# A change to a kernel

A Trainium2 kernel in Tile for eight cores. Each change is traced through the code before it is run; then its result is given, and at the end why.

## The inputs

From the reference program:

~~~python
kernel_name = 'mk_flamingo_gated_d1_seqx_r4_6f3e2f'
~~~

The reference program's inputs, by name, type and shape, before any split over the cores:

~~~text
x: bfloat16 [4, 512, 512]
ctx_512: bfloat16 [4, 64, 128]
g_xattn: bfloat16 [1]
g_ffn: bfloat16 [1]
L0_xattn_Wq: bfloat16 [2048, 512]
L0_xattn_w_kc_q: bfloat16 [16, 128, 384]
L0_xattn_w_kc_kv: bfloat16 [16, 128, 128]
L0_xattn_W_qr: bfloat16 [16, 384, 64]
L0_xattn_W_kr: bfloat16 [16, 128, 64]
L0_xattn_Wo: bfloat16 [512, 2048]
L0_ffn_gate_w: bfloat16 [2048, 512]
L0_ffn_gate_b: bfloat16 [2048]
L0_ffn_val_w: bfloat16 [2048, 512]
L0_ffn_val_b: bfloat16 [2048]
L0_ffn_out_w: bfloat16 [512, 2048]
L0_ffn_out_b: bfloat16 [512]
~~~

## The kernel

This version passes the check below.

~~~python
import numpy as np
from concourse import mybir
import concourse.bass as bass
ALL = ("core_a", "core_b", "hbm")
ALU = mybir.AluOpType
AF = mybir.ActivationFunctionType
AX = mybir.AxisListType
BF = mybir.dt.bfloat16
F16 = mybir.dt.float16
F32 = mybir.dt.float32
def input_shard_spec():
    return {
        "x": (("core_a", "core_b"), "hbm", None),
        "L0_xattn_Wq": (ALL, None),
        "L0_xattn_w_kc_q": (ALL, None, None),
        "L0_xattn_w_kc_kv": (ALL, None, None),
        "L0_xattn_W_qr": (ALL, None, None),
        "L0_xattn_W_kr": (ALL, None, None),
        "L0_xattn_Wo": (None, ALL),
        "L0_ffn_gate_w": (ALL, None),
        "L0_ffn_val_w": (ALL, None),
        "L0_ffn_out_w": (None, ALL),
    }
def _rope():
    D, L = 128, 64
    inv = (1.0 / (np.float32(10000.0) ** (np.arange(0, D, 2, dtype=np.float32) / np.float32(D)))).astype(np.float32)
    fr = np.arange(L, dtype=np.float32)[:, None] * inv[None, :]
    sin = np.repeat(np.sin(fr), 2, axis=-1).astype(np.float32)
    cos = np.repeat(np.cos(fr), 2, axis=-1).astype(np.float32)
    sinT = sin.T.copy()
    sinT[: D // 2] *= -1.0
    return np.ascontiguousarray(np.concatenate([cos.T, sinT], axis=1), dtype=np.float32)
def kernel(tc, ins, outs):
    nc = tc.nc
    out = outs[0]
    x_d = ins["x"][0]
    V, S, P, T = nc.vector, nc.scalar, nc.gpsimd, nc.tensor
    rope_d = nc.inline_tensor(_rope(), name="rope_tab")
    with tc.sbuf_pool(name="sb", bufs=1) as sb, tc.psum_pool(name="ps", bufs=1) as pp:
        def t(shape, dt, name, tag=None, bufs=1):
            return sb.tile(shape, dt, name=name, tag=tag or name, bufs=bufs)
        def mm(name, shape=(128, 512), dt=F32):
            return pp.tile(list(shape), dt, name=name, tag="mm", bufs=6)
        def tr(name, dt=BF):
            return pp.tile([128, 1024], dt, name=name, tag="tr", bufs=2)
        sums_r = t([128, 8, 3], F32, "sums_r")
        g_r = t([128, 8, 4, 2, 64], F16, "g_r")
        v_r = t([128, 8, 512], F16, "v_r")
        gv_r = [t([128, 8, 2, 4, 64], BF, f"gv_r{i}") for i in range(4)]
        o_r = [t([128, 8, 512], BF, f"o_r{i}") for i in range(2)]
        y_r = [t([128, 8, 512], BF, "y_r0"), t([128, 8, 256], BF, "y_r1"), t([128, 8, 256], BF, "y_r2")]
        S.preload_act_table(AF.Exp)
        wkcq = t([128, 2, 384], BF, "wkcq")
        nc.sync.dma_start(out=wkcq[:], in_=ins["L0_xattn_w_kc_q"].rearrange("h k q -> k h q"))
        wqr = t([128, 2, 3, 64], BF, "wqr")
        S.dma_start(out=wqr[:], in_=ins["L0_xattn_W_qr"].rearrange("h (p j) r -> p h j r", j=3))
        ctx = t([128, 2, 128], BF, "ctx")
        nc.sync.dma_start(out=ctx[:], in_=ins["ctx_512"].rearrange("(a b) l d -> (b l) a d", b=2))
        rope = t([128, 2, 64], F32, "rope")
        S.dma_start(out=rope[:], in_=rope_d[:, :].rearrange("p (a l) -> p a l", a=2))
        wkr = t([128, 2, 64], BF, "wkr")
        nc.sync.dma_start(out=wkr[:], in_=ins["L0_xattn_W_kr"].rearrange("h d r -> d h r"))
        wq = t([128, 2, 512], BF, "wq")
        nc.sync.dma_start(out=wq[:], in_=ins["L0_xattn_Wq"].rearrange("(h k) c -> k h c", k=128))
        gw = t([128, 2, 512], BF, "gw")
        vw = t([128, 2, 512], BF, "vw")
        ow = t([128, 4, 256], BF, "ow")
        nc.sync.dma_start(out=gw[:], in_=ins["L0_ffn_gate_w"].rearrange("(a p) c -> p a c", p=128))
        nc.sync.dma_start(out=vw[:], in_=ins["L0_ffn_val_w"].rearrange("(a p) c -> p a c", p=128))
        nc.sync.dma_start(out=ow[:], in_=ins["L0_ffn_out_w"].rearrange("(j p) h -> p j h", p=128))
        x = t([128, 2, 512], BF, "x")
        nc.sync.dma_start(out=x[:], in_=x_d.rearrange("(a p) c -> p a c", p=128))
        wkv = t([128, 2, 128], BF, "wkv")
        nc.sync.dma_start(out=wkv[:], in_=ins["L0_xattn_w_kc_kv"].rearrange("h k d -> k h d"))
        gts = t([128, 2], BF, "gts")
        nc.sync.dma_start(out=gts[:, 0:1], in_=ins["g_xattn"][:].unsqueeze(0).to_broadcast([128, 1]))
        nc.sync.dma_start(out=gts[:, 1:2], in_=ins["g_ffn"][:].unsqueeze(0).to_broadcast([128, 1]))
        wo = t([128, 4, 256], BF, "wo")
        nc.sync.dma_start(out=wo[:], in_=ins["L0_xattn_Wo"].rearrange("(j p) h -> p j h", p=128))
        bias = t([34, 2048], BF, "bias")
        nc.sync.dma_start(out=bias[0:2, :], in_=ins["L0_ffn_gate_b"][:].unsqueeze(0).to_broadcast([2, 2048]))
        nc.sync.dma_start(out=bias[32:34, :], in_=ins["L0_ffn_val_b"][:].unsqueeze(0).to_broadcast([2, 2048]))
        ob = t([128, 512], BF, "ob")
        nc.sync.dma_start(out=ob[:], in_=ins["L0_ffn_out_b"][:].unsqueeze(0).to_broadcast([128, 512]))
        ident = t([128, 128], BF, "ident")
        V.memset(ident[:], 0.0)
        P.affine_select(ident[:], ident[:], pattern=[[-1, 128]], compare_op=ALU.not_equal, fill=1.0, base=0, channel_multiplier=1)
        ident16 = t([128, 128], F16, "ident16")
        ones = t([128, 128], F32, "ones")
        V.memset(ones[:], 1.0)
        cst = t([128, 2], F32, "cst")
        V.memset(cst[:, 0:1], 0.5)
        V.memset(cst[:, 1:2], -0.5)
        bsrc = [t([128, 64], BF, f"bsrc{i}") for i in range(2)]
        for b in bsrc:
            V.memset(b[:], 0.0)
        tg = t([128, 2], F32, "tg")
        shared = [sums_r[:], g_r[:], v_r[:], *[g[:] for g in gv_r], *[o[:] for o in o_r], *[y[:] for y in y_r]]
        with tc.collective(replica_groups=[list(range(8))], shared_outs=shared, sems=12) as cc, \
                tc.manual_schedule(engines={mybir.EngineType.Pool, mybir.EngineType.PE, mybir.EngineType.DVE, mybir.EngineType.Activation}):
            nsem = iter(cc.sems)
            def bcast(dst, src, **kw):
                sem = next(nsem)
                inc = cc.remote_dma_broadcast_einops(dst, src, remote_sem=sem, **kw)
                cc.wait_inc(sem, inc, acquire=[dst])
            def copy(eng, dst, src):
                (eng.copy if eng is S else eng.tensor_copy)(dst, src)
            wkcqT = t([128, 2, 3, 128], BF, "wkcqT")
            for h in range(2):
                pt = tr(f"pt_kcq{h}")
                for j in range(3):
                    T.transpose(pt[:, j * 128:(j + 1) * 128], wkcq[:, h].rearrange("p (q j) -> p j q", j=3)[:, j, :], ident[:])
                copy(V if h else S, wkcqT[:, h].rearrange("p a b -> p (a b)"), pt[:, 0:384])
            pk = pp.tile([128, 1024], BF, name="pt_ctx", tag="mm", bufs=6)
            for a in range(2):
                T.transpose(pk[:, a * 128:(a + 1) * 128], ctx[:, a, :], ident[:])
                T.transpose(pk[0:64, 256 + a * 128:256 + (a + 1) * 128], ctx[:, a, 64:128], ident[:])
                T.transpose(pk[64:128, 256 + a * 128:256 + (a + 1) * 128], ctx[:, a, 0:64], ident[:])
            r1 = t([128, 4, 64], F32, "r1")
            r2 = t([128, 4, 64], F32, "r2")
            kvT = t([128, 4, 64], F16, "kvT")
            V.tensor_tensor(r1[:], pk[:, 0:256].rearrange("p (b l) -> p b l", b=4), rope[:, 0].unsqueeze(1).to_broadcast([128, 4, 64]), op=ALU.mult)
            V.tensor_tensor(r2[:], pk[:, 256:512].rearrange("p (b l) -> p b l", b=4), rope[:, 1].unsqueeze(1).to_broadcast([128, 4, 64]), op=ALU.mult)
            V.tensor_tensor(kvT[:], r1[:], r2[:], op=ALU.add)
            kv2 = kvT[:].rearrange("p b l -> p (b l)")
            pa = mm("pa")
            for h in range(2):
                for j in range(3):
                    T.matmul(pa[h * 64:(h + 1) * 64, 0:128], wqr[:, h, j, :], wkcqT[:, h, j, :], start=j == 0, stop=j == 2)
            aT = t([128, 128], F16, "aT")
            S.copy(aT[:], pa[:, 0:128])
            pkr = mm("pkr")
            T.matmul(pkr[:, 0:256], wkr[:].rearrange("p h r -> p (h r)"), kv2, start=True, stop=True)
            krT = t([128, 256], F16, "krT")
            V.tensor_copy(krT[:], pkr[:, 0:256])
            nT = t([128, 2, 256], F16, "nT")
            for h in range(2):
                pn = mm(f"pn{h}")
                T.matmul(pn[:, 0:256], aT[h * 64:(h + 1) * 64, :], krT[h * 64:(h + 1) * 64, :], start=True, stop=True)
                copy(V if h else S, nT[:, h], pn[:, 0:256])
            gs = t([128, 4, 2, 4, 2, 64], F16, "gs", tag="big0")
            for c in range(4):
                pg = mm(f"pg{c}", (128, 2, 4, 64))
                for h in range(2):
                    T.matmul(pg[:, h].rearrange("p b l -> p (b l)"), wq[:, h, c * 128:(c + 1) * 128], nT[:, h], start=True, stop=True)
                copy(V if c % 2 else S, gs[:, :, 0, c], pg[:].rearrange("p h b l -> p b h l"))
                if c % 2:
                    V.tensor_copy(gs[:, :, 1, c - 1:c + 1], gs[:, :, 0, c - 1:c + 1])
            bcast(g_r[:].rearrange("p r c h l -> p r (c h l)"), gs[:].rearrange("p b u c h l -> p (b u) (c h l)"), rearrange="R p S f -> S p R f")
            part = t([128, 3], F32, "part")
            V.tensor_reduce(part[:, 0:1], gw[:], axis=AX.XY, op=ALU.add, apply_absolute_value=True)
            junk = t([128, 1024], BF, "junk")
            S.activation(junk[:], vw[:].rearrange("p a c -> p (a c)"), AF.Abs, accum_out=part[:, 1:2])
            S.activation(junk[:], ow[:].rearrange("p a c -> p (a c)"), AF.Abs, accum_out=part[:, 2:3])
            pw = tr("pt_kv")
            for h in range(2):
                T.transpose(pw[:, h * 128:(h + 1) * 128], wkv[:, h, :], ident[:])
            po = tr("pt_wo")
            for h in range(2):
                for j in range(4):
                    k = h * 512 + j * 128
                    T.transpose(po[:, k:k + 128], wo[:, j, h * 128:(h + 1) * 128], ident[:])
            sp = mm("sp")
            T.matmul(sp[:, 0:3], ones[:], part[:], start=True, stop=True)
            sums = t([128, 3], F32, "sums")
            S.copy(sums[:], sp[:, 0:3])
            bcast(sums_r[:], sums[:], repeat="R p f -> S p R f")
            xns, sts = [], []
            for i in range(2):
                st = t([128, 6], F32, f"st1_{i}")
                mv = t([128, 2], F32, f"mv1_{i}")
                rs = t([128, 1], F32, f"rs1_{i}")
                V.bn_stats(st[:], x[:, i])
                V.bn_aggr(mv[:], st[:])
                V.tensor_scalar(rs[:], mv[:, 1:2], 1e-5, None, op0=ALU.add)
                P.tensor_tensor(rs[:], rs[:], cst[:, 1:2], op=ALU.pow)
                sts.append((mv, rs))
            V.tensor_copy(ident16[:], ident[:])
            wkvT = t([128, 2, 128], BF, "wkvT")
            S.copy(wkvT[:].rearrange("p h k -> p (h k)"), pw[:, 0:256])
            uT = t([128, 2, 256], F16, "uT")
            pu = mm("pu", (128, 2, 256))
            for h in range(2):
                T.matmul(pu[:, h], wkvT[:, h], kv2, start=True, stop=True)
            woT = t([128, 2, 512], BF, "woT")
            V.tensor_copy(woT[:, 1], po[:, 512:1024])
            S.copy(uT[:], pu[:])
            S.copy(woT[:, 0], po[:, 0:512])
            S.activation(tg[:], gts[:], AF.Tanh)
            for i in range(2):
                xn = t([128, 512], F16, f"xn{i}")
                V.tensor_scalar(xn[:], x[:, i], sts[i][0][:, 0:1], sts[i][1][:], op0=ALU.subtract, op1=ALU.mult)
                xns.append(xn)
            vs = t([128, 4, 2, 512], F16, "vs", tag="big1")
            pvs = []
            for b in range(4):
                pv = mm(f"pv{b}")
                for h in range(2):
                    T.matmul(pv[h * 64:(h + 1) * 64, :], uT[:, h, b * 64:(b + 1) * 64], woT[:, h], start=True, stop=True)
                pvs.append(pv)
            xnT = t([128, 4, 256], F16, "xnT")
            for i in range(2):
                px = tr(f"pt_x{i}", dt=F16)
                for c in range(4):
                    T.transpose(px[:, c * 128:(c + 1) * 128], xns[i][:, c * 128:(c + 1) * 128], ident16[:])
                copy(V, xnT[:, :, i * 128:(i + 1) * 128], px[:, 0:512].rearrange("p (c q) -> p c q", c=4))
            for b in range(4):
                if b % 2:
                    V.tensor_scalar(vs[:, b, 0], pvs[b][:], tg[:, 0:1], None, op0=ALU.mult)
                    V.tensor_copy(vs[:, b - 1:b + 1, 1], vs[:, b - 1:b + 1, 0])
                else:
                    S.activation(vs[:, b, 0], pvs[b][:], AF.Copy, scale=tg[:, 0:1])
            bcast(v_r[:], vs[:].rearrange("p b u c -> p (b u) c"), rearrange="R p S f -> S p R f")
            tot = t([128, 3], F32, "tot")
            V.tensor_reduce(tot[:], sums_r[:].rearrange("p r f -> p f r"), axis=AX.X, op=ALU.add)
            gam = t([128, 3], F32, "gam")
            V.tensor_scalar(gam[:], tot[:], 1.0 / (2048 * 512), 1e-5, op0=ALU.mult, op1=ALU.max)
            rg = t([128, 3], F32, "rg")
            V.reciprocal(rg[:], gam[:])
            gvs = t([128, 4, 2, 4, 64], BF, "gvs")
            os_ = t([128, 2, 512], BF, "os")
            qt = [t([128, 1024], BF, f"q{w}") for w in range(3)]
            def quant(w):
                src, q = (gw, vw, ow)[w], qt[w]
                V.tensor_scalar(q[:], src[:].rearrange("p a c -> p (a c)"), rg[:, w:w + 1], 192.0, op0=ALU.mult, op1=ALU.add)
                V.tensor_scalar(q[:], q[:], 191.0, 193.0, op0=ALU.max, op1=ALU.min)
            def qtr(w, a):
                pq = tr(f"pt_q{w}{a}")
                for c in range(4):
                    T.transpose(pq[:, c * 128:(c + 1) * 128], qt[w][:, a * 512 + c * 128:a * 512 + (c + 1) * 128], ident[:])
                return pq
            def qev(w, a, pq, eng):
                dst = gvs[:, 2 * a:2 * a + 2, w].rearrange("p i c k -> p c i k")
                srcp = pq[:, 0:512].rearrange("p (c i k) -> p c i k", c=4, i=2)
                if eng is V:
                    V.tensor_scalar(dst, srcp, -192.0, None, op0=ALU.add)
                else:
                    S.activation(dst, srcp, AF.Copy, bias=-192.0)
            def gvsend(i):
                bcast(gv_r[i][:].rearrange("p r w c k -> p r (w c k)"), gvs[:, i].rearrange("p w c k -> p (w c k)"), repeat="R p f -> S p R f")
            attn = [t([128, 1024], F16, f"attn{i}") for i in range(2)]
            sm = [t([128, 4, 16], F32, f"sm{i}") for i in range(2)]
            aTt = [t([128, 8, 128], F16, f"attnT{i}") for i in range(2)]
            ps, es, ds, pzs = {}, {}, {}, {}
            x1 = [t([128, 512], F32, f"x1_{i}") for i in range(2)]
            ks = [t([128, 8], F32, f"k_{i}") for i in range(2)]
            sxs = [t([128, 2], F32, f"sx{i}") for i in range(2)]
            xqT = [t([128, 4, 128], BF, f"xqT{i}") for i in range(2)]
            bT = [t([64, 128], BF, f"bT{i}") for i in range(2)]
            def hsl(hf):
                return slice(hf * 8, hf * 8 + 8)
            def v8(ap):
                return ap.rearrange("p (h k) -> p h k", h=8)
            def score(i, hf):
                p = ps[i, hf] = mm(f"s{i}{hf}")
                for c in range(4):
                    T.matmul(p[:], xnT[:, c, i * 128:(i + 1) * 128], g_r[:, 4 * hf:4 * hf + 4, c], start=c == 0, stop=c == 3)
            def rmax(i, hf):
                V.tensor_reduce(sm[i][:, 0, hsl(hf)], v8(ps[i, hf][:]), axis=AX.X, op=ALU.max, negate=(hf == 0))
            def sub(i):
                ds[i] = t([128, 512], F32, f"d{i}")
                V.tensor_tensor(v8(ds[i][:]), v8(ps[i, 1][:]), sm[i][:, 0, hsl(1)].unsqueeze(2).to_broadcast([128, 8, 64]), op=ALU.subtract)
            def exp(i, hf):
                e = es[i, hf] = t([128, 512], F16, f"e{i}{hf}")
                if hf == 0:
                    for h in range(8):
                        S.activation(e[:, h * 64:(h + 1) * 64], ps[i, 0][:, h * 64:(h + 1) * 64], AF.Exp, bias=sm[i][:, 0, h:h + 1], accum_out=sm[i][:, 1, h:h + 1])
                else:
                    S.activation(e[:], ds[i][:], AF.Exp)
            def norm(i, hf):
                ev = v8(es[i, hf][:])
                if hf:
                    V.tensor_reduce(sm[i][:, 1, hsl(1)], ev, axis=AX.X, op=ALU.add)
                V.reciprocal(sm[i][:, 2, hsl(hf)], sm[i][:, 1, hsl(hf)])
                V.tensor_tensor(v8(attn[i][:, hf * 512:(hf + 1) * 512]), ev, sm[i][:, 2, hsl(hf)].unsqueeze(2).to_broadcast([128, 8, 64]), op=ALU.mult)
            def attnT(i, hf, pt2):
                for r in range(4 * hf, 4 * hf + 4):
                    T.transpose(pt2[:, r * 128:(r + 1) * 128], attn[i][:, r * 128:(r + 1) * 128], ident16[:])
            def attnTev(i, hf, pt2, eng):
                copy(eng, aTt[i][:, 4 * hf:4 * hf + 4].rearrange("p a b -> p (a b)"), pt2[:, hf * 512:(hf + 1) * 512])
            def av(i):
                pz = pzs[i] = mm(f"pz{i}")
                T.matmul(pz[:], ident[:], x[:, i], start=True, stop=False)
                for r in range(8):
                    T.matmul(pz[:], aTt[i][:, r], v_r[:, r], start=False, stop=r == 7)
            def x1ev(i):
                S.activation(x1[i][:], pzs[i][:], AF.Copy, accum_out=ks[i][:, 0:1])
            xqs = {}
            def ln2(i):
                k_, pz = ks[i], pzs[i]
                V.tensor_reduce(k_[:, 1:2], pz[:], axis=AX.X, op=ALU.max)
                V.tensor_reduce(k_[:, 2:3], pz[:], axis=AX.X, op=ALU.min)
                V.tensor_scalar(k_[:, 0:1], k_[:, 0:1], -1.0 / 512.0, None, op0=ALU.mult)
                V.tensor_scalar(k_[:, 3:4], k_[:, 2:3], k_[:, 0:1], -1.0, op0=ALU.add, op1=ALU.mult)
                V.scalar_tensor_tensor(k_[:, 4:5], k_[:, 1:2], k_[:, 0:1], k_[:, 3:4], op0=ALU.add, op1=ALU.max)
                V.tensor_scalar(k_[:, 4:5], k_[:, 4:5], 3.1622776e-8, 1.0 / 127.0, op0=ALU.max, op1=ALU.mult)
                V.reciprocal(k_[:, 5:6], k_[:, 4:5])
                V.tensor_scalar(k_[:, 6:7], k_[:, 0:1], k_[:, 5:6], 1536.0, op0=ALU.mult, op1=ALU.add)
                xqs[i] = t([128, 512], F16, f"xq{i}")
                V.tensor_scalar(xqs[i][:], x1[i][:], k_[:, 5:6], k_[:, 6:7], op0=ALU.mult, op1=ALU.add)
            def xqtr(i):
                pxq = tr(f"pt_xq{i}", dt=F16)
                for c in range(4):
                    T.transpose(pxq[:, c * 128:(c + 1) * 128], xqs[i][:, c * 128:(c + 1) * 128], ident16[:])
                V.tensor_scalar(xqT[i][:].rearrange("p c q -> p (c q)"), pxq[:, 0:512], -1536.0, None, op0=ALU.add)
            sds = [t([128, 2], F32, f"sd{i}") for i in range(2)]
            def var(i):
                st = t([128, 6], F32, f"st2_{i}")
                mv = t([128, 2], F32, f"mv2_{i}")
                V.bn_stats(st[:], x1[i][:])
                V.bn_aggr(mv[:], st[:])
                V.tensor_scalar(sds[i][:, 0:1], mv[:, 1:2], 1e-5, None, op0=ALU.add)
                P.tensor_tensor(sds[i][:, 1:2], sds[i][:, 0:1], cst[:, 1:2], op=ALU.pow)
            def scales(i):
                V.tensor_scalar(sxs[i][:], gam[:, 0:2], ks[i][:, 4:5], sds[i][:, 1:2], op0=ALU.mult, op1=ALU.mult)
                isx = t([128, 2], F32, f"isx{i}")
                V.reciprocal(isx[:], sxs[i][:])
                bv = bsrc[i][:].rearrange("p (w q) -> p w q", w=2)
                V.tensor_copy(bv[:, :, 0], isx[:])
                V.tensor_tensor(bv[:, :, 1], isx[:], bv[:, :, 0], op=ALU.subtract)
            def btr(i):
                pb = tr(f"pt_b{i}")
                T.transpose(pb[0:64, 0:128], bsrc[i][:], ident[:])
                V.tensor_copy(bT[i][:], pb[0:64, 0:128])
            hs_ = [t([128, 8, 4, 64], F32, f"h{i}", tag=f"big{i}") for i in range(2)]
            ams = [t([128, 8], F32, f"am{i}") for i in range(2)]
            bsl = bias[:].rearrange("q (r i k) -> q r i k", r=8, i=4)
            pgv = {}
            def ffn(i, ch):
                pgv[i, ch] = (mm(f"fg{i}{ch}"), mm(f"fv{i}{ch}"))
                for w, pw_ in enumerate(pgv[i, ch]):
                    for c in range(4):
                        T.matmul(pw_[:], xqT[i][:, c], gv_r[ch][:, :, w, c], start=c == 0, stop=False)
            def ffnb(i, ch):
                pg, pv = pgv[i, ch]
                T.matmul(pg[:], bT[i][0:2, :], bsl[0:2, :, ch], start=False, stop=True)
                T.matmul(pv[:], bT[i][32:34, :], bsl[32:34, :, ch], start=False, stop=True)
            def act(i, ch):
                pg, pv = pgv[i, ch]
                sg = t([128, 512], F32, f"sg{i}{ch}", tag="sg", bufs=3)
                S.activation(sg[:], pg[:], AF.Silu, scale=sxs[i][:, 0:1])
                hv = hs_[i][:, :, ch]
                V.scalar_tensor_tensor(hv, pv[:].rearrange("p (r k) -> p r k", r=8), sxs[i][:, 1:2], sg[:].rearrange("p (r k) -> p r k", r=8), op0=ALU.mult, op1=ALU.mult)
                V.tensor_reduce(ams[i][:, ch:ch + 1], hv, axis=AX.XY, op=ALU.max, apply_absolute_value=True)
            hq = [t([128, 2048], F16, f"hq{i}") for i in range(2)]
            def hquant(i):
                am = ams[i]
                V.tensor_reduce(am[:, 4:5], am[:, 0:4], axis=AX.X, op=ALU.max)
                V.tensor_scalar(am[:, 4:5], am[:, 4:5], 1e-5, 1.0 / 127.0, op0=ALU.max, op1=ALU.mult)
                V.reciprocal(am[:, 5:6], am[:, 4:5])
                hf_ = hs_[i][:].rearrange("p r i k -> p (r i k)")
                for q in range(4):
                    sl = slice(q * 512, (q + 1) * 512)
                    if q % 2:
                        S.activation(hq[i][:, sl], hf_[:, sl], AF.Copy, scale=am[:, 5:6], bias=1536.0)
                    else:
                        V.tensor_scalar(hq[i][:, sl], hf_[:, sl], am[:, 5:6], 1536.0, op0=ALU.mult, op1=ALU.add)
                V.tensor_scalar(am[:, 6:7], am[:, 4:5], gam[:, 2:3], tg[:, 1:2], op0=ALU.mult, op1=ALU.mult)
            hT = [t([128, 16, 128], BF, f"hT{i}") for i in range(2)]
            def htr(i, q):
                ph = tr(f"pt_h{i}{q}", dt=F16)
                for j in range(4):
                    T.transpose(ph[:, j * 128:(j + 1) * 128], hq[i][:, (q * 4 + j) * 128:(q * 4 + j + 1) * 128], ident16[:])
                dst = hT[i][:, q * 4:q * 4 + 4].rearrange("p a b -> p (a b)")
                if q % 2:
                    S.activation(dst, ph[:, 0:512], AF.Copy, bias=-1536.0)
                else:
                    V.tensor_scalar(dst, ph[:, 0:512], -1536.0, None, op0=ALU.add)
            quant(0)
            quant(1)
            pq0 = qtr(0, 0)
            pq1 = qtr(1, 0)
            qev(0, 0, pq0, S)
            qev(1, 0, pq1, V)
            gvsend(0)
            gvsend(1)
            score(0, 0)
            score(0, 1)
            rmax(0, 0)
            exp(0, 0)
            rmax(0, 1)
            sub(0)
            exp(0, 1)
            score(1, 0)
            score(1, 1)
            pq0 = qtr(0, 1)
            pq1 = qtr(1, 1)
            rmax(1, 0)
            qev(0, 1, pq0, S)
            qev(1, 1, pq1, S)
            gvsend(2)
            gvsend(3)
            pt2 = tr("pt_a0", dt=F16)
            norm(0, 0)
            attnT(0, 0, pt2)
            norm(0, 1)
            attnTev(0, 0, pt2, V)
            attnT(0, 1, pt2)
            attnTev(0, 1, pt2, V)
            av(0)
            exp(1, 0)
            rmax(1, 1)
            sub(1)
            x1ev(0)
            norm(1, 0)
            exp(1, 1)
            S.preload_act_table(AF.Silu)
            ln2(0)
            xqtr(0)
            pt2 = tr("pt_a1", dt=F16)
            attnT(1, 0, pt2)
            norm(1, 1)
            attnTev(1, 0, pt2, S)
            attnT(1, 1, pt2)
            attnTev(1, 1, pt2, V)
            var(0)
            ffn(0, 0)
            av(1)
            x1ev(1)
            quant(2)
            scales(0)
            btr(0)
            ffnb(0, 0)
            act(0, 0)
            ffn(0, 1)
            ffnb(0, 1)
            ln2(1)
            xqtr(1)
            act(0, 1)
            var(1)
            for a in range(2):
                pq = tr(f"pt_o{a}")
                for j in range(4):
                    T.transpose(pq[:, j * 128:(j + 1) * 128], qt[2][:, j * 256 + a * 128:j * 256 + (a + 1) * 128], ident[:])
                if a:
                    V.tensor_scalar(os_[:, a], pq[:, 0:512], -192.0, None, op0=ALU.add)
                else:
                    S.activation(os_[:, a], pq[:, 0:512], AF.Copy, bias=-192.0)
                bcast(o_r[a][:], os_[:, a], repeat="R p f -> S p R f")
            ffn(0, 2)
            ffnb(0, 2)
            scales(1)
            act(0, 2)
            btr(1)
            ffn(0, 3)
            ffnb(0, 3)
            act(0, 3)
            hquant(0)
            tob = t([128, 512], F32, "tob")
            P.tensor_scalar(tob[:], ob[:], tg[:, 1:2], 0.0, op0=ALU.mult, op1=ALU.add)
            for i in range(2):
                P.tensor_tensor(x1[i][:], x1[i][:], tob[:], op=ALU.add)
            ffn(1, 0)
            ffnb(1, 0)
            act(1, 0)
            htr(0, 0)
            htr(0, 1)
            ffn(1, 1)
            ffnb(1, 1)
            act(1, 1)
            htr(0, 2)
            htr(0, 3)
            for ch in (2, 3):
                ffn(1, ch)
                ffnb(1, ch)
                act(1, ch)
            hquant(1)
            ov = out[:].flatten_outer_dims().rearrange("(r t p) c -> t p r c", r=8, t=2)
            def fin(i, p, n, py):
                cs = slice(p * 512 // n, (p + 1) * 512 // n)
                y = t([128, 512 // n], BF, f"y{i}{p}")
                V.scalar_tensor_tensor(y[:], py[:, cs], ams[i][:, 6:7], x1[i][:, cs], op0=ALU.mult, op1=ALU.add)
                yr = y_r[i + p]
                bcast(yr[:], y[:], repeat="R p f -> S p R f")
                nc.sync.dma_start(out=ov[i][:, :, cs], in_=yr[:])
            py = mm("py0")
            for k in range(16):
                T.matmul(py[:], hT[0][:, k], o_r[k % 2][:, k // 2], start=k == 0, stop=k == 15)
            fin(0, 0, 1, py)
            py = mm("py1")
            htr(1, 0)
            htr(1, 1)
            for q in range(4):
                for k in range(q * 4, q * 4 + 4):
                    T.matmul(py[:, 0:256], hT[1][:, k], o_r[k % 2][:, k // 2, 0:256], start=k == 0, stop=k == 15)
                if q < 2:
                    htr(1, q + 2)
            fin(1, 0, 2, py)
            py = mm("py2")
            for k in range(16):
                T.matmul(py[:, 256:512], hT[1][:, k], o_r[k % 2][:, k // 2, 256:512], start=k == 0, stop=k == 15)
            fin(1, 1, 2, py)
~~~

## The check

Each version is built for the chip and then run in the instruction-level simulator with its race detector on. The run must end, and the outputs must be finite and agree with the reference within bounds. A version can fail by a data race, a semaphore race, a deadlock, NaN or inf, wrong values, a read of memory that it has not written, or a refusal by the build. The simulator fills memory that was never written with NaN and refuses most reads of bytes that still belong to an earlier tile. Tile gives a tile its slot at its first write; tiles of one tag take their slots in the order in which the code first writes them, while other ready work may be reordered; a deadlock over slots is found when the kernel is built.

## Change 1, to the kernel above

~~~diff
--- before.py
+++ after.py
@@ -60,18 +60,18 @@
         S.dma_start(out=rope[:], in_=rope_d[:, :].rearrange("p (a l) -> p a l", a=2))
         wkr = t([128, 2, 64], BF, "wkr")
         nc.sync.dma_start(out=wkr[:], in_=ins["L0_xattn_W_kr"].rearrange("h d r -> d h r"))
-        wq = t([128, 2, 512], BF, "wq")
-        nc.sync.dma_start(out=wq[:], in_=ins["L0_xattn_Wq"].rearrange("(h k) c -> k h c", k=128))
         gw = t([128, 2, 512], BF, "gw")
         vw = t([128, 2, 512], BF, "vw")
         ow = t([128, 4, 256], BF, "ow")
         nc.sync.dma_start(out=gw[:], in_=ins["L0_ffn_gate_w"].rearrange("(a p) c -> p a c", p=128))
         nc.sync.dma_start(out=vw[:], in_=ins["L0_ffn_val_w"].rearrange("(a p) c -> p a c", p=128))
         nc.sync.dma_start(out=ow[:], in_=ins["L0_ffn_out_w"].rearrange("(j p) h -> p j h", p=128))
+        wq = t([128, 2, 512], BF, "wq")
+        nc.sync.dma_start(out=wq[:], in_=ins["L0_xattn_Wq"].rearrange("(h k) c -> k h c", k=128))
+        wkv = t([128, 2, 128], BF, "wkv")
+        nc.sync.dma_start(out=wkv[:], in_=ins["L0_xattn_w_kc_kv"].rearrange("h k d -> k h d"))
         x = t([128, 2, 512], BF, "x")
         nc.sync.dma_start(out=x[:], in_=x_d.rearrange("(a p) c -> p a c", p=128))
-        wkv = t([128, 2, 128], BF, "wkv")
-        nc.sync.dma_start(out=wkv[:], in_=ins["L0_xattn_w_kc_kv"].rearrange("h k d -> k h d"))
         gts = t([128, 2], BF, "gts")
         nc.sync.dma_start(out=gts[:, 0:1], in_=ins["g_xattn"][:].unsqueeze(0).to_broadcast([128, 1]))
         nc.sync.dma_start(out=gts[:, 1:2], in_=ins["g_ffn"][:].unsqueeze(0).to_broadcast([128, 1]))
@@ -86,11 +86,11 @@
         V.memset(ident[:], 0.0)
         P.affine_select(ident[:], ident[:], pattern=[[-1, 128]], compare_op=ALU.not_equal, fill=1.0, base=0, channel_multiplier=1)
         ident16 = t([128, 128], F16, "ident16")
+        V.tensor_copy(ident16[:], ident[:])
+        wrm = t([128, 512], BF, "wrm")
+        V.memset(wrm[:], 0.0)
         ones = t([128, 128], F32, "ones")
         V.memset(ones[:], 1.0)
-        cst = t([128, 2], F32, "cst")
-        V.memset(cst[:, 0:1], 0.5)
-        V.memset(cst[:, 1:2], -0.5)
         bsrc = [t([128, 64], BF, f"bsrc{i}") for i in range(2)]
         for b in bsrc:
             V.memset(b[:], 0.0)
@@ -105,6 +105,15 @@
                 cc.wait_inc(sem, inc, acquire=[dst])
             def copy(eng, dst, src):
                 (eng.copy if eng is S else eng.tensor_copy)(dst, src)
+            nw = [0]
+            def warm(n):
+                nw[0] += 1
+                p = mm(f"warm{nw[0]}")
+                for _ in range(n):
+                    T.matmul(p[:], wrm[:, 0:128], wrm[:], start=True, stop=True)
+            warm(4)
+            part = t([128, 4], F32, "part")
+            junk = t([128, 1024], BF, "junk")
             wkcqT = t([128, 2, 3, 128], BF, "wkcqT")
             for h in range(2):
                 pt = tr(f"pt_kcq{h}")
@@ -127,18 +136,30 @@
             for h in range(2):
                 for j in range(3):
                     T.matmul(pa[h * 64:(h + 1) * 64, 0:128], wqr[:, h, j, :], wkcqT[:, h, j, :], start=j == 0, stop=j == 2)
+            warm(3)
             aT = t([128, 128], F16, "aT")
             S.copy(aT[:], pa[:, 0:128])
+            S.activation(junk[:], gw[:].rearrange("p a c -> p (a c)"), AF.Abs, accum_out=part[:, 0:1])
+            S.activation(junk[:], vw[:].rearrange("p a c -> p (a c)"), AF.Abs, accum_out=part[:, 1:2])
             pkr = mm("pkr")
             T.matmul(pkr[:, 0:256], wkr[:].rearrange("p h r -> p (h r)"), kv2, start=True, stop=True)
+            warm(2)
             krT = t([128, 256], F16, "krT")
             V.tensor_copy(krT[:], pkr[:, 0:256])
+            V.tensor_reduce(part[:, 2:3], ow[:, 0:2], axis=AX.XY, op=ALU.add, apply_absolute_value=True)
             nT = t([128, 2, 256], F16, "nT")
             for h in range(2):
                 pn = mm(f"pn{h}")
                 T.matmul(pn[:, 0:256], aT[h * 64:(h + 1) * 64, :], krT[h * 64:(h + 1) * 64, :], start=True, stop=True)
                 copy(V if h else S, nT[:, h], pn[:, 0:256])
+            pw = tr("pt_kv")
+            for h in range(2):
+                T.transpose(pw[:, h * 128:(h + 1) * 128], wkv[:, h, :], ident[:])
+            V.tensor_reduce(part[:, 3:4], ow[:, 2:4], axis=AX.XY, op=ALU.add, apply_absolute_value=True)
+            wkvT = t([128, 2, 128], BF, "wkvT")
+            S.copy(wkvT[:].rearrange("p h k -> p (h k)"), pw[:, 0:256])
             gs = t([128, 4, 2, 4, 2, 64], F16, "gs", tag="big0")
+            pgs = []
             for c in range(4):
                 pg = mm(f"pg{c}", (128, 2, 4, 64))
                 for h in range(2):
@@ -146,84 +167,72 @@
                 copy(V if c % 2 else S, gs[:, :, 0, c], pg[:].rearrange("p h b l -> p b h l"))
                 if c % 2:
                     V.tensor_copy(gs[:, :, 1, c - 1:c + 1], gs[:, :, 0, c - 1:c + 1])
+            sp = mm("sp")
+            T.matmul(sp[:, 0:3], ones[:], part[:, 0:3], start=True, stop=False)
+            T.matmul(sp[:, 2:3], ones[:], part[:, 3:4], start=False, stop=True)
+            sums = t([128, 3], F32, "sums")
+            S.copy(sums[:], sp[:, 0:3])
+            bcast(sums_r[:], sums[:], repeat="R p f -> S p R f")
             bcast(g_r[:].rearrange("p r c h l -> p r (c h l)"), gs[:].rearrange("p b u c h l -> p (b u) (c h l)"), rearrange="R p S f -> S p R f")
-            part = t([128, 3], F32, "part")
-            V.tensor_reduce(part[:, 0:1], gw[:], axis=AX.XY, op=ALU.add, apply_absolute_value=True)
-            junk = t([128, 1024], BF, "junk")
-            S.activation(junk[:], vw[:].rearrange("p a c -> p (a c)"), AF.Abs, accum_out=part[:, 1:2])
-            S.activation(junk[:], ow[:].rearrange("p a c -> p (a c)"), AF.Abs, accum_out=part[:, 2:3])
-            pw = tr("pt_kv")
-            for h in range(2):
-                T.transpose(pw[:, h * 128:(h + 1) * 128], wkv[:, h, :], ident[:])
+            S.activation(tg[:], gts[:], AF.Tanh)
             po = tr("pt_wo")
             for h in range(2):
                 for j in range(4):
                     k = h * 512 + j * 128
                     T.transpose(po[:, k:k + 128], wo[:, j, h * 128:(h + 1) * 128], ident[:])
-            sp = mm("sp")
-            T.matmul(sp[:, 0:3], ones[:], part[:], start=True, stop=True)
-            sums = t([128, 3], F32, "sums")
-            S.copy(sums[:], sp[:, 0:3])
-            bcast(sums_r[:], sums[:], repeat="R p f -> S p R f")
-            xns, sts = [], []
-            for i in range(2):
-                st = t([128, 6], F32, f"st1_{i}")
-                mv = t([128, 2], F32, f"mv1_{i}")
-                rs = t([128, 1], F32, f"rs1_{i}")
-                V.bn_stats(st[:], x[:, i])
-                V.bn_aggr(mv[:], st[:])
-                V.tensor_scalar(rs[:], mv[:, 1:2], 1e-5, None, op0=ALU.add)
-                P.tensor_tensor(rs[:], rs[:], cst[:, 1:2], op=ALU.pow)
-                sts.append((mv, rs))
-            V.tensor_copy(ident16[:], ident[:])
-            wkvT = t([128, 2, 128], BF, "wkvT")
-            S.copy(wkvT[:].rearrange("p h k -> p (h k)"), pw[:, 0:256])
             uT = t([128, 2, 256], F16, "uT")
             pu = mm("pu", (128, 2, 256))
             for h in range(2):
                 T.matmul(pu[:, h], wkvT[:, h], kv2, start=True, stop=True)
+            S.copy(uT[:], pu[:])
             woT = t([128, 2, 512], BF, "woT")
             V.tensor_copy(woT[:, 1], po[:, 512:1024])
-            S.copy(uT[:], pu[:])
             S.copy(woT[:, 0], po[:, 0:512])
-            S.activation(tg[:], gts[:], AF.Tanh)
+            xns, mvs, rss = [], [], []
             for i in range(2):
-                xn = t([128, 512], F16, f"xn{i}")
-                V.tensor_scalar(xn[:], x[:, i], sts[i][0][:, 0:1], sts[i][1][:], op0=ALU.subtract, op1=ALU.mult)
-                xns.append(xn)
+                st = t([128, 6], F32, f"st1_{i}")
+                mvs.append(t([128, 2], F32, f"mv1_{i}"))
+                rss.append(t([128, 1], F32, f"rs1_{i}"))
+                V.bn_stats(st[:], x[:, i])
+                V.bn_aggr(mvs[i][:], st[:])
+                P.tensor_scalar(rss[i][:], mvs[i][:, 1:2], 1e-5, -0.5, op0=ALU.add, op1=ALU.pow)
+            tot = t([128, 3], F32, "tot")
+            V.tensor_reduce(tot[:], sums_r[:].rearrange("p r f -> p f r"), axis=AX.X, op=ALU.add)
+            xns = [t([128, 512], F16, f"xn{i}") for i in range(2)]
+            V.tensor_scalar(xns[0][:], x[:, 0], mvs[0][:, 0:1], rss[0][:], op0=ALU.subtract, op1=ALU.mult)
+            gam = t([128, 3], F32, "gam")
+            V.tensor_scalar(gam[:], tot[:], 1.0 / (2048 * 512), 1e-5, op0=ALU.mult, op1=ALU.max)
+            V.tensor_scalar(xns[1][:], x[:, 1], mvs[1][:, 0:1], rss[1][:], op0=ALU.subtract, op1=ALU.mult)
+            rg = t([128, 3], F32, "rg")
+            V.reciprocal(rg[:], gam[:])
             vs = t([128, 4, 2, 512], F16, "vs", tag="big1")
             pvs = []
-            for b in range(4):
+            def vmm(b):
                 pv = mm(f"pv{b}")
                 for h in range(2):
                     T.matmul(pv[h * 64:(h + 1) * 64, :], uT[:, h, b * 64:(b + 1) * 64], woT[:, h], start=True, stop=True)
                 pvs.append(pv)
             xnT = t([128, 4, 256], F16, "xnT")
-            for i in range(2):
+            def xtr(i):
                 px = tr(f"pt_x{i}", dt=F16)
                 for c in range(4):
                     T.transpose(px[:, c * 128:(c + 1) * 128], xns[i][:, c * 128:(c + 1) * 128], ident16[:])
-                copy(V, xnT[:, :, i * 128:(i + 1) * 128], px[:, 0:512].rearrange("p (c q) -> p c q", c=4))
-            for b in range(4):
-                if b % 2:
+                copy(V if i else S, xnT[:, :, i * 128:(i + 1) * 128], px[:, 0:512].rearrange("p (c q) -> p c q", c=4))
+            def vev(b):
+                if b == 3:
                     V.tensor_scalar(vs[:, b, 0], pvs[b][:], tg[:, 0:1], None, op0=ALU.mult)
-                    V.tensor_copy(vs[:, b - 1:b + 1, 1], vs[:, b - 1:b + 1, 0])
                 else:
                     S.activation(vs[:, b, 0], pvs[b][:], AF.Copy, scale=tg[:, 0:1])
-            bcast(v_r[:], vs[:].rearrange("p b u c -> p (b u) c"), rearrange="R p S f -> S p R f")
-            tot = t([128, 3], F32, "tot")
-            V.tensor_reduce(tot[:], sums_r[:].rearrange("p r f -> p f r"), axis=AX.X, op=ALU.add)
-            gam = t([128, 3], F32, "gam")
-            V.tensor_scalar(gam[:], tot[:], 1.0 / (2048 * 512), 1e-5, op0=ALU.mult, op1=ALU.max)
-            rg = t([128, 3], F32, "rg")
-            V.reciprocal(rg[:], gam[:])
+                if b % 2:
+                    V.tensor_copy(vs[:, b - 1:b + 1, 1], vs[:, b - 1:b + 1, 0])
             gvs = t([128, 4, 2, 4, 64], BF, "gvs")
             os_ = t([128, 2, 512], BF, "os")
             qt = [t([128, 1024], BF, f"q{w}") for w in range(3)]
             def quant(w):
                 src, q = (gw, vw, ow)[w], qt[w]
-                V.tensor_scalar(q[:], src[:].rearrange("p a c -> p (a c)"), rg[:, w:w + 1], 192.0, op0=ALU.mult, op1=ALU.add)
-                V.tensor_scalar(q[:], q[:], 191.0, 193.0, op0=ALU.max, op1=ALU.min)
+                eng = P if w == 1 else V
+                eng.tensor_scalar(q[:], src[:].rearrange("p a c -> p (a c)"), rg[:, w:w + 1], 192.0, op0=ALU.mult, op1=ALU.add)
+                eng.tensor_scalar(q[:], q[:], 191.0, 193.0, op0=ALU.max, op1=ALU.min)
             def qtr(w, a):
                 pq = tr(f"pt_q{w}{a}")
                 for c in range(4):
@@ -240,6 +249,7 @@
                 bcast(gv_r[i][:].rearrange("p r w c k -> p r (w c k)"), gvs[:, i].rearrange("p w c k -> p (w c k)"), repeat="R p f -> S p R f")
             attn = [t([128, 1024], F16, f"attn{i}") for i in range(2)]
             sm = [t([128, 4, 16], F32, f"sm{i}") for i in range(2)]
+            rc = [t([128, 16], F16, f"rc{i}") for i in range(2)]
             aTt = [t([128, 8, 128], F16, f"attnT{i}") for i in range(2)]
             ps, es, ds, pzs = {}, {}, {}, {}
             x1 = [t([128, 512], F32, f"x1_{i}") for i in range(2)]
@@ -271,8 +281,9 @@
                 ev = v8(es[i, hf][:])
                 if hf:
                     V.tensor_reduce(sm[i][:, 1, hsl(1)], ev, axis=AX.X, op=ALU.add)
-                V.reciprocal(sm[i][:, 2, hsl(hf)], sm[i][:, 1, hsl(hf)])
-                V.tensor_tensor(v8(attn[i][:, hf * 512:(hf + 1) * 512]), ev, sm[i][:, 2, hsl(hf)].unsqueeze(2).to_broadcast([128, 8, 64]), op=ALU.mult)
+                with nc.allow_low_precision("the probabilities are fp16 as well"):
+                    V.reciprocal(rc[i][:, hsl(hf)], sm[i][:, 1, hsl(hf)])
+                V.tensor_tensor(v8(attn[i][:, hf * 512:(hf + 1) * 512]), ev, rc[i][:, hsl(hf)].unsqueeze(2).to_broadcast([128, 8, 64]), op=ALU.mult)
             def attnT(i, hf, pt2):
                 for r in range(4 * hf, 4 * hf + 4):
                     T.transpose(pt2[:, r * 128:(r + 1) * 128], attn[i][:, r * 128:(r + 1) * 128], ident16[:])
@@ -284,20 +295,21 @@
                 for r in range(8):
                     T.matmul(pz[:], aTt[i][:, r], v_r[:, r], start=False, stop=r == 7)
             def x1ev(i):
-                S.activation(x1[i][:], pzs[i][:], AF.Copy, accum_out=ks[i][:, 0:1])
+                S.activation(junk[:, 0:512], pzs[i][:], AF.Copy, scale=-1.0 / (512.0 * 127.0), accum_out=ks[i][:, 0:1])
+                S.copy(x1[i][:], pzs[i][:])
             xqs = {}
             def ln2(i):
                 k_, pz = ks[i], pzs[i]
                 V.tensor_reduce(k_[:, 1:2], pz[:], axis=AX.X, op=ALU.max)
                 V.tensor_reduce(k_[:, 2:3], pz[:], axis=AX.X, op=ALU.min)
-                V.tensor_scalar(k_[:, 0:1], k_[:, 0:1], -1.0 / 512.0, None, op0=ALU.mult)
-                V.tensor_scalar(k_[:, 3:4], k_[:, 2:3], k_[:, 0:1], -1.0, op0=ALU.add, op1=ALU.mult)
-                V.scalar_tensor_tensor(k_[:, 4:5], k_[:, 1:2], k_[:, 0:1], k_[:, 3:4], op0=ALU.add, op1=ALU.max)
-                V.tensor_scalar(k_[:, 4:5], k_[:, 4:5], 3.1622776e-8, 1.0 / 127.0, op0=ALU.max, op1=ALU.mult)
+                V.tensor_scalar(k_[:, 3:4], k_[:, 1:2], 1.0 / 127.0, k_[:, 0:1], op0=ALU.mult, op1=ALU.add)
+                V.tensor_scalar(k_[:, 4:5], k_[:, 2:3], -1.0 / 127.0, k_[:, 0:1], op0=ALU.mult, op1=ALU.subtract)
+                V.tensor_scalar(k_[:, 7:8], k_[:, 0:1], 127.0, None, op0=ALU.mult)
+                V.scalar_tensor_tensor(k_[:, 4:5], k_[:, 3:4], 3.1622776e-8 / 127.0, k_[:, 4:5], op0=ALU.max, op1=ALU.max)
                 V.reciprocal(k_[:, 5:6], k_[:, 4:5])
-                V.tensor_scalar(k_[:, 6:7], k_[:, 0:1], k_[:, 5:6], 1536.0, op0=ALU.mult, op1=ALU.add)
+                V.tensor_scalar(k_[:, 6:7], k_[:, 7:8], k_[:, 5:6], 1536.0, op0=ALU.mult, op1=ALU.add)
                 xqs[i] = t([128, 512], F16, f"xq{i}")
-                V.tensor_scalar(xqs[i][:], x1[i][:], k_[:, 5:6], k_[:, 6:7], op0=ALU.mult, op1=ALU.add)
+                V.tensor_scalar(xqs[i][:], pz[:], k_[:, 5:6], k_[:, 6:7], op0=ALU.mult, op1=ALU.add)
             def xqtr(i):
                 pxq = tr(f"pt_xq{i}", dt=F16)
                 for c in range(4):
@@ -307,17 +319,15 @@
             def var(i):
                 st = t([128, 6], F32, f"st2_{i}")
                 mv = t([128, 2], F32, f"mv2_{i}")
-                V.bn_stats(st[:], x1[i][:])
+                V.bn_stats(st[:], pzs[i][:])
                 V.bn_aggr(mv[:], st[:])
-                V.tensor_scalar(sds[i][:, 0:1], mv[:, 1:2], 1e-5, None, op0=ALU.add)
-                P.tensor_tensor(sds[i][:, 1:2], sds[i][:, 0:1], cst[:, 1:2], op=ALU.pow)
-            def scales(i):
-                V.tensor_scalar(sxs[i][:], gam[:, 0:2], ks[i][:, 4:5], sds[i][:, 1:2], op0=ALU.mult, op1=ALU.mult)
+                P.tensor_scalar(sds[i][:, 1:2], mv[:, 1:2], 1e-5, -0.5, op0=ALU.add, op1=ALU.pow)
+                P.tensor_scalar(sxs[i][:], gam[:, 0:2], ks[i][:, 4:5], sds[i][:, 1:2], op0=ALU.mult, op1=ALU.mult)
                 isx = t([128, 2], F32, f"isx{i}")
-                V.reciprocal(isx[:], sxs[i][:])
+                P.tensor_scalar(isx[:], sxs[i][:], -1.0, None, op0=ALU.pow)
                 bv = bsrc[i][:].rearrange("p (w q) -> p w q", w=2)
-                V.tensor_copy(bv[:, :, 0], isx[:])
-                V.tensor_tensor(bv[:, :, 1], isx[:], bv[:, :, 0], op=ALU.subtract)
+                P.tensor_copy(bv[:, :, 0], isx[:])
+                P.tensor_tensor(bv[:, :, 1], isx[:], bv[:, :, 0], op=ALU.subtract)
             def btr(i):
                 pb = tr(f"pt_b{i}")
                 T.transpose(pb[0:64, 0:128], bsrc[i][:], ident[:])
@@ -366,50 +376,61 @@
                     S.activation(dst, ph[:, 0:512], AF.Copy, bias=-1536.0)
                 else:
                     V.tensor_scalar(dst, ph[:, 0:512], -1536.0, None, op0=ALU.add)
+            vmm(0)
+            vmm(1)
+            xtr(0)
+            xtr(1)
+            vmm(2)
+            vmm(3)
+            vev(0)
             quant(0)
+            vev(1)
+            vev(2)
+            vev(3)
+            bcast(v_r[:], vs[:].rearrange("p b u c -> p (b u) c"), rearrange="R p S f -> S p R f")
             quant(1)
             pq0 = qtr(0, 0)
+            score(0, 0)
+            score(0, 1)
+            rmax(0, 0)
+            qev(0, 0, pq0, S)
             pq1 = qtr(1, 0)
-            qev(0, 0, pq0, S)
+            exp(0, 0)
+            rmax(0, 1)
+            sub(0)
             qev(1, 0, pq1, V)
             gvsend(0)
             gvsend(1)
-            score(0, 0)
-            score(0, 1)
-            rmax(0, 0)
-            exp(0, 0)
-            rmax(0, 1)
-            sub(0)
             exp(0, 1)
             score(1, 0)
             score(1, 1)
             pq0 = qtr(0, 1)
             pq1 = qtr(1, 1)
+            norm(0, 0)
+            qev(0, 1, pq0, S)
+            norm(0, 1)
+            pt2 = tr("pt_a0", dt=F16)
+            attnT(0, 0, pt2)
             rmax(1, 0)
-            qev(0, 1, pq0, S)
+            attnTev(0, 0, pt2, V)
+            attnT(0, 1, pt2)
+            attnTev(0, 1, pt2, V)
             qev(1, 1, pq1, S)
             gvsend(2)
             gvsend(3)
-            pt2 = tr("pt_a0", dt=F16)
-            norm(0, 0)
-            attnT(0, 0, pt2)
-            norm(0, 1)
-            attnTev(0, 0, pt2, V)
-            attnT(0, 1, pt2)
-            attnTev(0, 1, pt2, V)
             av(0)
             exp(1, 0)
             rmax(1, 1)
             sub(1)
+            exp(1, 1)
             x1ev(0)
-            norm(1, 0)
-            exp(1, 1)
             S.preload_act_table(AF.Silu)
             ln2(0)
+            norm(1, 0)
             xqtr(0)
+            norm(1, 1)
             pt2 = tr("pt_a1", dt=F16)
             attnT(1, 0, pt2)
-            norm(1, 1)
             attnTev(1, 0, pt2, S)
             attnT(1, 1, pt2)
             attnTev(1, 1, pt2, V)
@@ -417,17 +438,20 @@
             ffn(0, 0)
             av(1)
             x1ev(1)
-            quant(2)
-            scales(0)
             btr(0)
             ffnb(0, 0)
             act(0, 0)
+            ln2(1)
             ffn(0, 1)
             ffnb(0, 1)
-            ln2(1)
             xqtr(1)
+            var(1)
             act(0, 1)
-            var(1)
+            quant(2)
+            ffn(0, 2)
+            ffnb(0, 2)
+            act(0, 2)
+            btr(1)
             for a in range(2):
                 pq = tr(f"pt_o{a}")
                 for j in range(4):
@@ -437,11 +461,6 @@
                 else:
                     S.activation(os_[:, a], pq[:, 0:512], AF.Copy, bias=-192.0)
                 bcast(o_r[a][:], os_[:, a], repeat="R p f -> S p R f")
-            ffn(0, 2)
-            ffnb(0, 2)
-            scales(1)
-            act(0, 2)
-            btr(1)
             ffn(0, 3)
             ffnb(0, 3)
             act(0, 3)
~~~

### Trace

1. The diff, hunk by hunk:
 - Loads: `wq`, `wkv` and `x` change places on the sync queue.
 - Constants: `cst` goes, `ident16` is filled early, and `wrm` [128,512] bf16 is new.
 - `warm(n)`: new tiles `warm1..3` in tag `mm`, plus early `part` [128,4] and `junk`.
 - Abs sums: `gw` and `vw` go to Activation, `ow` in two halves to DVE; `pt_kv` and `wkvT` move up; `sp` gets a second matmul; the `sums_r` send goes before `g_r`.
 - LN1: Pool pow with immediates; `tot`, `gam` and `rg` move up.
 - `vmm`, `xtr` and `vev` become functions; `quant(1)` goes to Pool.
 - `norm`: fp16 `rc`. `x1ev`, `ln2` and `var` are rewritten, and `scales` is folded into `var` on Pool.
 - The call order changes.

2. Removed names. `cst` was read by the LN1 pow and the `var` pow; both lines are replaced by `P.tensor_scalar(..., 1e-5, -0.5, op0=ALU.add, op1=ALU.pow)`. `scales(0)` and `scales(1)` are both deleted with the function. `sds[i][:, 0:1]` is no longer written, and only column 1 is read. `sm[:, 2]` loses its writer and its reader together. No dangling read.

3. Moved reads. `part` columns 0 and 1 come from Activation, 2 and 3 from `V.tensor_reduce(part[:, 2:3], ow[:, 0:2]...)` and its `ow[:, 2:4]` twin, all before `sp`. `wkvT` is written before `pu`. `tg` is written by Tanh before `vev(0)`. `sxs` is written in `var(0)`, before `act(0, 0)`. `bsrc[0]` is written there too, before `btr(0)`; `var(1)` stands before `btr(1)`. `var` reads `ks[:, 4:5]`, so `ln2` must come first: `ln2(0)` precedes `var(0)` and `ln2(1)` precedes `var(1)`. All are covered.

4. Does the split `sp` sum lose column 2? The first matmul, `sp[:, 0:3]` with start=True, clears the bank's bits and sets columns 0 to 2. The second, `sp[:, 2:3]` with start=False, meets a set bit and adds. The Trainium skill's PSUM page states that flag 0 accumulates where the bit is set and that the last flag has no effect on hardware, so on a chip columns 0 and 1 without their own stop are still valid. Column 2 holds both `ow` halves, 4*256 = 1024 elements per partition.

5. `mm` slots, six of them. Writes run warm1, pt_ctx, pa, warm2, pkr, warm3, pn0, pn1, pg0..3, sp, pu, pv0..3, s00, s01. The warm tiles have no reader, so they free after their matmuls. Can four live `pv` tiles block? `pu` is read by `S.copy(uT...)` before `vmm(0)`, so four are live and s00, s01 make six; s10 and s11 then need pv slots, and `vev(0..3)` is listed well before `score(1, 0)`.
 Later, `pz0` is now held to `var(0)` by `V.bn_stats(st[:], pzs[i][:])`. `ffn(0, 0)` follows `var(0)`; s10 and s11 are already read by `exp(1, 0)` and `sub(1)`. With pz1, fg00, fv00, fg01, fv01 five are live; `ffn(0, 2)` needs two more, and `act(0, 0)` and `var(1)` precede it. No cycle.

6. `tr` slots, two of them. pt_kv is evacuated before pt_x0, and pt_wo is copied to `woT` before pt_x1. pt_q00 follows `xtr`. pt_q01 and pt_q11 take both slots ahead of pt_a0, which is first written by `attnT(0, 0)`. Does that stall? `qev(0, 1, pq0, S)` stands before it in program order and frees pt_q01's slot; it waits on nothing behind pt_a0. `qev(1, 1)` frees the other before pt_xq0 is needed. pt_a1 takes pt_a0's slot after `attnTev(0, 1)`. The remaining tiles each have their evacuation listed before the second successor.

7. Cross-engine order. Pool now carries the LN1 pow, `quant(1)` and the body of `var`. `gvsend(0)` needs `qev(1, 0)`, which needs `quant(1)`, listed earlier on Pool. `tot` on DVE waits for `sums_r`; the send's inputs all precede it, and every core runs the same order, so no core waits on a send behind its own wait. The twelve semaphores are drawn once each: 1+1+1+4+2+3 = 12.

8. Operands on Pool. `mvs`, `sds`, `sxs`, `gam`, `ks`, `bsrc`, `gw` and `qt[1]` are all SBUF; no Pool instruction touches PSUM. Pow was already in use on Pool in tensor form with these data. `sxs` is gamma times scale times rstd, all positive, so pow -1.0 stays finite. `quant(1)` keeps the bf16 rounding at 192, where the spacing is 1, then clips to 191..193. The Trainium skill does not say how Pool rounds on a bf16 store; nothing printed shows it differing.

9. `ln2` arithmetic. The accumulator gives k0 = -mean/127. k3 = max/127 + k0 = (max-mean)/127. k4 = -min/127 - k0 = (mean-min)/127. k4 becomes the larger, floored at 3.16e-8/127: the old value. k7 = 127*k0 = -mean, and k6 = -mean/k4 + 1536. `xqs` from `pz` equals the old one from `x1`, since `x1` was an fp32 copy. The bf16 `junk` output does not narrow the sum: the skill's activation-table page says the accumulator adds fp32 results.

10. PSUM sharing on `pz`. Activation reads it twice in `x1ev`, DVE reads it in `ln2` and `var`. Two readers in one bank would collide, but these are accesses to one tile by two engines, which the framework's bank tracking serialises. `x1` is later altered by Pool with `tob`, and `var` no longer reads it.

11. `rc` in fp16. The softmax sums lie between about 1 and 64, so reciprocals are from 1/64 to 1, within normal fp16; relative error is near 5e-4, like that of the fp16 `attn`. The reciprocal sits inside `nc.allow_low_precision`.

12. Tables and space. Exp for both tiles ends before `S.preload_act_table(AF.Silu)`. SBUF grows by `wrm` 1024 bytes and two `rc` of 32 bytes, with `cst` removed; the tiles come to about 196 KiB against about 208, so it fits.

13. Weighing: no fault is found. The riskiest new access is the partial accumulation into `sp[:, 2:3]`, closed by `start=False` after the start=True matmul set that column's bit. The longer life of `pz` is closed by `var(0)` standing before `ffn(0, 0)`. Residual doubt lies in the Pool tensor-scalar pow forms. The forecast is that the version passes.

Verdict before the run: it passes the check (chance of passing: 80 in 100).

### Result

The version was refused by the build.

~~~text
AssertionError: tensor_scalar on nc.gpsimd: op0=add and op1=pow must each be one of bypass, add, subtract, mult, max, min, is_equal, is_gt, is_ge, is_le, is_lt, the Pool engine's TENSOR_SCALAR op set (neuron-cc: NCC_IXCG966 "Instruction engine check failed (Pool)"; a bit-vector op pair is a Vector-engine-only form there, NCC_IBIR766). not_equal and the bit-vector ops run on nc.vector.tensor_scalar; divide, pow, mod and abs_max on neither engine's tensor_scalar
~~~

## Trying a fix

The message refuses a gpsimd tensor_scalar with op0=add and op1=pow, because pow is outside the Pool set; it adds that pow runs on neither engine's tensor_scalar, so moving the line to DVE is no cure. Change 1 wrote that pair in the LN1 loop, into `rss[i]`, and again in `var`, into `sds[i][:, 1:2]`; `isx` has the same slip with op0=pow and -1.0. The LN1 line is reached first. The former kernel took the power with `P.tensor_tensor` against a column of `cst`, which the change removed. A repair that takes all three powers with `P.tensor_tensor` has to supply exponent tiles again: -0.5 for the two rstd lines, -1.0 over two columns for `isx`. Splitting add from pow there keeps all this work on Pool, as the change intends. Step 8 saw the older tensor form but took it as cover for the new one.

~~~diff
--- before.py
+++ after.py
@@ -92,4 +92,7 @@
         ones = t([128, 128], F32, "ones")
         V.memset(ones[:], 1.0)
+        cst = t([128, 3], F32, "cst")
+        V.memset(cst[:, 0:1], -0.5)
+        V.memset(cst[:, 1:3], -1.0)
         bsrc = [t([128, 64], BF, f"bsrc{i}") for i in range(2)]
         for b in bsrc:
@@ -196,5 +199,6 @@
                 V.bn_stats(st[:], x[:, i])
                 V.bn_aggr(mvs[i][:], st[:])
-                P.tensor_scalar(rss[i][:], mvs[i][:, 1:2], 1e-5, -0.5, op0=ALU.add, op1=ALU.pow)
+                P.tensor_scalar(rss[i][:], mvs[i][:, 1:2], 1e-5, 0.0, op0=ALU.add, op1=ALU.add)
+                P.tensor_tensor(rss[i][:], rss[i][:], cst[:, 0:1], op=ALU.pow)
             tot = t([128, 3], F32, "tot")
             V.tensor_reduce(tot[:], sums_r[:].rearrange("p r f -> p f r"), axis=AX.X, op=ALU.add)
@@ -322,8 +326,9 @@
                 V.bn_stats(st[:], pzs[i][:])
                 V.bn_aggr(mv[:], st[:])
-                P.tensor_scalar(sds[i][:, 1:2], mv[:, 1:2], 1e-5, -0.5, op0=ALU.add, op1=ALU.pow)
+                P.tensor_scalar(sds[i][:, 0:1], mv[:, 1:2], 1e-5, 0.0, op0=ALU.add, op1=ALU.add)
+                P.tensor_tensor(sds[i][:, 1:2], sds[i][:, 0:1], cst[:, 0:1], op=ALU.pow)
                 P.tensor_scalar(sxs[i][:], gam[:, 0:2], ks[i][:, 4:5], sds[i][:, 1:2], op0=ALU.mult, op1=ALU.mult)
                 isx = t([128, 2], F32, f"isx{i}")
-                P.tensor_scalar(isx[:], sxs[i][:], -1.0, None, op0=ALU.pow)
+                P.tensor_tensor(isx[:], sxs[i][:], cst[:, 1:3], op=ALU.pow)
                 bv = bsrc[i][:].rearrange("p (w q) -> p w q", w=2)
                 P.tensor_copy(bv[:, :, 0], isx[:])
~~~

Every pow is now a Pool tensor_tensor, the form that passed before; the remaining Pool tensor_scalar pairs use only add, mult, max and min. The `cst` tile holds 12 bytes per partition and is filled before its readers, and all values raised to a power are positive. What remains is whatever the early refusal hid: the mixed fp32 and bf16 subtract into `bsrc` on Pool, the partial accumulation into `sp`, and the longer life of the `pz` tiles. None shows a fault on reading. Chance of passing: 77 in 100.

The patched version passed the check.

The run confirms that the build accepts the three powers as `P.tensor_tensor` and that the check passes; the patched version was not run on a chip. The patch cures the fault for the check. It gives up the fused add and power in two places and brings back `cst`, as one tile. No run tested the `isx` line alone. "The form that passed before" holds for the instruction only: `isx` came from `V.reciprocal`.

## Why change 1 failed

The op set belongs to the instruction and engine together, and the rule comes from the build's message: pow has no place in a `tensor_scalar` on Pool or Vector, while Pool's `tensor_tensor` takes it. The two rstd lines were protected before the change because the addition stood alone on DVE and the power was a separate `P.tensor_tensor` against `cst`; `isx` was protected by `V.reciprocal`.

On a chip. The build refuses this version, so no program exists and nothing reaches a chip.

The trace in hindsight. Step 8 failed: "Pow was already in use on Pool in tensor form with these data." It checked memory space and values, then carried legality from `tensor_tensor` over to `tensor_scalar`. Step 2 had quoted the new form and accepted it as a replacement; step 13 named the doubt but let it pass. The code gave a sign: the passing kernel split addition and pow over two instructions and kept `cst` for the exponent.

Step 8 has two smaller errors. "With these data" does not hold for `sxs`, whose inverse came from `V.reciprocal` before the change. It also lists `gw` as a Pool operand, but `quant(1)` reads `vw`; both are in SBUF, so its point about memory space stands. Step 12's 196 KiB total is shown without a sum; the printed shapes come to nearer 198 KiB, which is still under 208. The patched version passed, so the slot order of step 5 and the split sum of step 4 held in the check.

To carry over. When a change moves an ALU op such as pow from `tensor_tensor` into `tensor_scalar`, on Pool or on Vector, check the op against that instruction's own set, because legality in the one form says nothing of the other.
